# A change to a kernel

A Trainium2 kernel in raw Bass. Each change is traced through the code before it is run; then its result is given, and at the end why.

## The inputs

From the reference program:

~~~python
kernel_name = 'mk_seq_preln_d1_jaxref_r8_45be99'
~~~

The reference program's inputs, by name, type and shape:

~~~text
L0_attn_x: float32 [4, 512, 256]
L0_attn_Wq: float32 [256, 2048]
L0_attn_Wk: float32 [256, 512]
L0_attn_Wv: float32 [256, 512]
L0_attn_Wo: float32 [2048, 256]
L0_attn_gq: float32 [128]
L0_attn_gk: float32 [128]
L0_ffn_w_router: float32 [8, 256]
L0_ffn_wg: float32 [8, 640, 256]
L0_ffn_wu: float32 [8, 640, 256]
L0_ffn_wd: float32 [8, 256, 640]
L0_ffn_sg: float32 [2, 640, 256]
L0_ffn_su: float32 [2, 640, 256]
L0_ffn_sd: float32 [2, 256, 640]
~~~

## The kernel

This version passes the check below. Parts that the changes do not touch are left out, as marked.

~~~python
import concourse.bass as bass
from concourse import mybir
from contextlib import ExitStack
from math import sqrt
F32 = mybir.dt.float32
F32R = mybir.dt.float32r
ALU = mybir.AluOpType
ACT = mybir.ActivationFunctionType
AX = mybir.AxisListType
P = 128
BATCH, SEQ, HID = 4, 512, 256
HEADS, KV, D = 16, 4, 128
GROUP = HEADS // KV
QT = SEQ // P
KT = HID // P
TILES = BATCH * QT
GW = GROUP * D
STEPS = QT * KV
LAG = 2
RAW = 6
# ... lines 21 to 36 stand in the diff
        def sb(name, shape, dt=F32):
            return ctx.enter_context(nc.sbuf_tensor(name, shape, dt))
        def bank(name):
            return ctx.enter_context(nc.psum_tensor(name, [P, 512], F32))
        def sem(name):
            return ctx.enter_context(nc.semaphore(name))
        def f32(ap):
            return ap.bitcast(F32)
        KV_COLS, ALL_COLS = 2 * KV * D, (2 * KV + HEADS) * D
        w_hi, w_lo = sb("w_hi", [P, KT, ALL_COLS], F32R), sb("w_lo", [P, KT, ALL_COLS], F32R)
        wo_hi, wo_lo = sb("wo_hi", [P, HEADS, HID], F32R), sb("wo_lo", [P, HEADS, HID], F32R)
        kT_hi, kT_lo = sb("kT_hi", [P, KV, SEQ], F32R), sb("kT_lo", [P, KV, SEQ], F32R)
        v_hi, v_lo = sb("v_hi", [P, QT, KV * D], F32R), sb("v_lo", [P, QT, KV * D], F32R)
        x_tok = sb("x_tok", [P, QT, HID])
        xn = sb("xn", [P, HID])
        xnT_hi, xnT_lo = sb("xnT_hi", [P, 2, HID], F32R), sb("xnT_lo", [P, 2, HID], F32R)
        k_tok, kn = sb("k_tok", [P, KV * D]), sb("kn", [P, KV * D])
        q_tok = sb("q_tok", [P, 2, GW])
# ... lines 55 to 67 stand in the diff
        rq, rstd = sb("rq", [P, KV + 1, GROUP]), sb("rstd", [P, 2])
        rowmax, nbias = sb("rowmax", [P, STEPS, GROUP]), sb("nbias", [P, STEPS, GROUP])
        rowsum, rinv = sb("rowsum", [P, STEPS, GROUP]), sb("rinv", [P, STEPS, GROUP])
        raw = probs[:, :, :, :].rearrange("p a h s -> p (a h s)").rearrange("p (r c) -> p r c", r=RAW)
        shared = [bank("shared0"), bank("shared1")]
        scores = [bank("scores0"), bank("scores1"), bank("scores2")]
        flip = [bank("flip0"), bank("flip1")]
        mixed = bank("mixed")
        s_const, s_zero = sem("s_const"), sem("s_zero")
# ... lines 77 to 83 stand in the diff
        s_xnT, s_kT, s_v, s_qT = sem("s_xnT"), sem("s_kT"), sem("s_v"), sem("s_qT")
        s_sq, s_ssq, s_rms_eps, s_rms = sem("s_sq"), sem("s_ssq"), sem("s_rms_eps"), sem("s_rms")
        s_kn = sem("s_kn")
        s_scores, s_max, s_nbias, s_exp, s_rinv, s_probs = (
            sem("s_scores"), sem("s_max"), sem("s_nbias"), sem("s_exp"), sem("s_rinv"), sem("s_probs"))
        s_flip, s_pT_hi, s_pT = sem("s_flip"), sem("s_pT_hi"), sem("s_pT")
# ... lines 90 to 99 stand in the diff
                return w_hi[:, k, c:c + 1024], w_lo[:, k, c:c + 1024]
            h = (n - 6) * 4
            return (wo_hi[:, h:h + 4, :].rearrange("p h n -> p (h n)"),
                    wo_lo[:, h:h + 4, :].rearrange("p h n -> p (h n)"))
        @block.sync
        def _(sp):
            for free in s_stored:
                sp.sem_inc(free, 32)
            for i in range(QT):
                sp.dma_start(x_tok[:, i, :], x[i * P:(i + 1) * P, :]).then_inc(s_x[i], 16)
# ... lines 110 to 148 left out
        def _(pool):
# ... lines 150 to 160 left out
            pool.affine_select(out=diagonal, in_=diagonal, compare_op=ALU.is_ge, fill=NEG,
                               base=0, pattern=[[-1, P]], channel_multiplier=1).then_inc(s_const, 1)
            def layernorm_scale(n):
                pool.wait_ge(s_eps, n)
                pool.tensor_tensor(rstd[:, 0:1], mv_eps[:, 0:1], power[:, 0:1], ALU.pow).then_inc(s_rstd, 1)
            def rms_scale(slot, n):
                pool.wait_ge(s_rms_eps, n)
                pool.tensor_tensor(rq[:, slot, :], ssq_eps[:, :], power[:, :], ALU.pow).then_inc(s_rms, 1)
            layernorm_scale(1)
# ... lines 170 to 219 stand in the diff
                elif kind == "V":
                    nc.scalar.activation(v_hi[:, i, :], src[:, :], ACT.Copy).then_inc(s_hi, 1)
                elif kind == "QT":
                    nc.scalar.activation(qT_hi[:, g % 2, :], src[:, :], ACT.Copy).then_inc(s_hi, 1)
                elif kind == "KT":
# ... lines 225 to 296 stand in the diff
            def split_weights(n):
                dve.wait_ge(s_w_hi, n + 1)
                high, lo_ = piece_parts(n)
                low(lo_, raw[:, n % RAW, :], high, s_w_lo)
            def layernorm_stats(src, n):
                nc.vector.bn_stats(stats[:, :], src).then_inc(s_bn, 1)
                dve.wait_ge(s_bn, n)
                hold()
                nc.vector.bn_aggr(mv[:, 0:2], stats[:, :]).then_inc(s_var, 1)
                dve.wait_ge(s_var, n)
                nc.vector.tensor_scalar(mv_eps[:, 0:1], mv[:, 1:2], 1e-5, None, ALU.add).then_inc(s_eps, 1)
            def layernorm_apply(out_, src, n, sem_):
                dve.wait_ge(s_rstd, n)
                nc.vector.tensor_scalar(out_, src, mv[:, 0:1], rstd[:, 0:1],
                                        ALU.subtract, ALU.mult).then_inc(sem_, 1)
            def sum_squares(slot, parity, n):
                dve.wait_ge(s_sq, n)
                nc.vector.tensor_reduce(ssq[:, slot, :],
# ... lines 315 to 325 stand in the diff
                                        k_tok[:, :].rearrange("p (g d) -> p g d", d=D),
                                        rq[:, KV, :].unsqueeze(2).to_broadcast([P, KV, D]),
                                        ALU.mult).then_inc(s_kn, 1)
            def fill(kind, i, g, n, parity, hi):
                src = shared[parity]
                if kind in ("K", "Q"):
                    dve.wait_ge(s_fill, n + 1)
                    tok = k_tok[:, :] if kind == "K" else q_tok[:, g % 2, :]
                    nc.vector.tensor_copy(tok, src[:, :]).then_inc(s_drain, 1)
                    return
                dve.wait_ge(s_hi, hi)
                if kind == "XT":
                    low(xnT_lo[:, i % 2, :], src[:, 0:HID], xnT_hi[:, i % 2, :], s_drain)
                elif kind == "V":
                    low(v_lo[:, i, :], src[:, :], v_hi[:, i, :], s_drain)
                elif kind == "QT":
                    low(qT_lo[:, g % 2, :], src[:, :], qT_hi[:, g % 2, :], s_drain)
                elif kind == "KT":
                    s = i % QT * P
                    nc.vector.scalar_tensor_tensor(
# ... lines 346 to 352 stand in the diff
            nc.vector.scalar_tensor_tensor(out=gscale[:, :], in0=gains[:, 0:1], scalar=1.0 / sqrt(D),
                                           in1=gains[:, 1:2], op0=ALU.mult, op1=ALU.mult).then_inc(s_gscale, 1)
            dve.wait_ge(s_gscale, 1)
            dve.wait_ge(s_x[0], 16)
            layernorm_stats(x_tok[:, 0, :], 1)
            dve.wait_ge(s_const, 8)
# ... lines 359 to 471 stand in the diff
                nc.tensor.matmul(out_, a_lo, b_hi, start=first, stop=False)
                nc.tensor.matmul(out_, a_hi, b_lo, start=False, stop=False)
                return nc.tensor.matmul(out_, a_hi, b_hi, start=False, stop=last)
            def project(out_, parity, c):
                for k in range(KT):
                    last = product(out_, xnT_hi[:, parity, k * P:(k + 1) * P], xnT_lo[:, parity, k * P:(k + 1) * P],
                                   w_hi[:, k, c:c + 512], w_lo[:, k, c:c + 512], k == 0, k == KT - 1)
                return last
            def turn(out_, src, tiles):
# ... lines 481 to 493 stand in the diff
                elif kind == "Q":
                    last = project(to, i % 2, KV_COLS + g * GW)
                elif kind == "KT":
                    pe.wait_ge(s_kn, tile)
                    last = turn(to, kn, KV)
# ... lines 499 to 588 stand in the diff
ROWS = BT * P
PAIRS = [(0, 2), (2, 2), (4, 1)]
PAIR_AT = [0, 2 * KT * 2 * P, 2 * KT * 4 * P]
DOWN_AT = 2 * KT * INNER
WCOLS = DOWN_AT + IT * HID
LAST_AT = WCOLS - HID
PIECE_AT = PAIR_AT + [DOWN_AT, LAST_AT, WCOLS]
PIECES_E = len(PIECE_AT) - 1
META = EXPERTS + 1
WIDE = HID + META
SHARED, SHARED_BLOCKS = 2, BATCH * SEQ // ROWS
TOP = 2
BLOCKS = TOP * BATCH * SEQ // ROWS + EXPERTS - 1
# ... lines 602 to 610 left out
    for first, count in PAIRS:
        cols = slice(first * P, (first + count) * P)
# ... lines 613 to 615 left out
def build_experts(nc, packed, wr, out, x2_dram, x2n_dram, slots_dram):
    ctx = ExitStack()
    with ctx:
        def sb(name, shape, dt=F32):
            return ctx.enter_context(nc.sbuf_tensor(name, shape, dt))
        def bank(name):
            return ctx.enter_context(nc.psum_tensor(name, [P, 512], F32))
        def sem(name):
            return ctx.enter_context(nc.semaphore(name))
        def f32(ap):
            return ap.bitcast(F32)
# ... lines 627 to 637 left out
        before, ones = sb("before", [P, P]), sb("ones", [P, P])
        wr_sb = sb("wr_sb", [P, KT, EXPERTS])
        wr_hi, wr_lo = sb("wr_hi", [P, KT, EXPERTS], F32R), sb("wr_lo", [P, KT, EXPERTS], F32R)
        TE = [P, TILES, EXPERTS]
        score, first_of, second_of = sb("score", TE), sb("first_of", TE), sb("second_of", TE)
        tmp, count, place = sb("tmp", TE), sb("count", TE), sb("place", TE)
# ... lines 644 to 647 left out
        slot_f, slot = sb("slot_f", [P, TOP, TILES]), sb("slot", [P, TOP, TILES], mybir.dt.int32)
# ... lines 649 to 680 left out
        s_w_hi, s_w = sem("e_w_hi"), sem("e_w")
# ... lines 682 to 685 left out
        s_y, s_res, s_stored = sem("e_y"), sem("e_res"), sem("e_stored")
# ... lines 687 to 894 left out
            def step(ins):
                steps[0] += 1
                ins.then_inc(s_rt, 1)
                dve.wait_ge(s_rt, steps[0])
            def low(out_, src, hi, s):
                nc.vector.tensor_tensor(out_, src, f32(hi), ALU.subtract).then_inc(s, 1)
# ... lines 901 to 1087 left out
            def product(out_, a_hi, a_lo, b_hi, b_lo, first, last):
                nc.tensor.matmul(out_, a_lo, b_hi, start=first, stop=False)
                nc.tensor.matmul(out_, a_hi, b_lo, start=False, stop=False)
                return nc.tensor.matmul(out_, a_hi, b_hi, start=False, stop=last)
# ... lines 1092 to 1220 left out
    def scratch(name, rows, columns=HID):
# ... lines 1222 to 1231 left out
    x2, x2n, slots = scratch("x2_dram", tokens), scratch("x2n_dram", tokens), scratch("slots_dram", BLOCKS * ROWS, WIDE)
# ... lines 1233 to 1236 left out
~~~

## The check

Each version is built for the chip and then run in the instruction-level simulator with its race detector on. The run must end, and the outputs must be finite and agree with the reference within bounds. A version can fail by a data race, a semaphore race, a deadlock, NaN or inf, wrong values, a read of memory that it has not written, or a refusal by the build. The simulator fills memory that was never written with NaN and refuses most reads of bytes that still belong to an earlier tile.

## Change 1, to the kernel above

~~~diff
--- before.py
+++ after.py
@@ -21,16 +21,46 @@
 NEG = -1.0e30
 def lookahead(i, g):
     if g == 0:
-        return [("V", i, 0), ("Q", i, 2), ("QT", i, 1)]
+        return ([("V", i, 0)] if i else []) + [("Q", i, 2), ("QT", i, 1)]
     if g == 1:
         return [("XT", i + 1, 0), ("Q", i, 3), ("QT", i, 2)]
     if g == 2:
-        first = [("WO", i - 1, 0)] if i else []
-        return first + [("K", i + 1, 0), ("Q", i + 1, 0), ("QT", i, 3)]
+        return [("WO", i - 1, 0)] + ([] if i else [("V", i, 0)]) + [("K", i + 1, 0), ("Q", i + 1, 0), ("QT", i, 3)]
     return [("KT", i + 1, 0), ("Q", i + 1, 1), ("QT", i + 1, 0)]
 FIRST_FILLS = [("XT", 0, 0), ("K", 0, 0), ("Q", 0, 0), ("KT", 0, 0), ("Q", 0, 1), ("QT", 0, 0)]
-FILLS = 1 + sum(len(lookahead(i, g)) for i in range(QT) for g in range(KV))
-PT_FILLS = KV * QT * (QT + 1) // 2
+NFIRST = len(FIRST_FILLS)
+HIGH_FILLS = ("XT", "V", "QT", "KT")
+def fills_before(u, kinds=("XT", "V", "QT", "KT", "K", "Q", "WO")):
+    return sum(kind in kinds for v in range(u) for kind, _, _ in lookahead(v // KV, v % KV))
+def flips_before(u):
+    return sum(v // KV + 1 for v in range(u))
+FILLS, HIGHS, SQUARES, FLIPS = fills_before(STEPS), fills_before(STEPS, HIGH_FILLS), fills_before(STEPS, ("K", "Q")), flips_before(STEPS)
+NORMS = 2 * QT
+assert FILLS % 2 == 0 and FLIPS % 2 == 0
+HIGHS0, SQUARES0, NORMS0 = 3, 3, 1
+PEEL = LAG + 1
+def count(batch, per_batch, within):
+    reg, after = batch
+    return reg * per_batch + after * per_batch + within
+def before_step(batch, u, back):
+    reg, after = batch
+    if u >= back:
+        return batch, u - back
+    if isinstance(reg, int) and reg + after == 0:
+        return None
+    return (reg, after - 1), u - back + STEPS
+def all_steps(engine, step):
+    for u in range(PEEL):
+        step((0, 0), u)
+    with engine.Fori(0, BATCH - 1) as b:
+        for u in range(PEEL, STEPS):
+            step((b, 0), u)
+        for u in range(PEEL):
+            step((b, 1), u)
+    for u in range(PEEL, STEPS):
+        step((0, BATCH - 1), u)
+def norms_before(u):
+    return (u + 1) // 2
 def build_attention(nc, x, wq, wk, wv, wo, gq, gk, x_next, x2_dram, x2n_dram, slots_dram, out):
     ctx = ExitStack()
     with ctx:
@@ -55,13 +85,15 @@
         squares = sb("squares", [P, 2, GW])
         qT_hi, qT_lo = sb("qT_hi", [P, 2, GW], F32R), sb("qT_lo", [P, 2, GW], F32R)
         probs = sb("probs", [P, LAG + 1, GROUP, SEQ])
+        probs_first = sb("probs_first", [P, GROUP, P])
         pT_hi, pT_lo = sb("pT_hi", [P, QT, GW], F32R), sb("pT_lo", [P, QT, GW], F32R)
         oT_hi, oT_lo = sb("oT_hi", [P, HEADS * P], F32R), sb("oT_lo", [P, HEADS * P], F32R)
-        x2, x2n = sb("x2", [P, 2, HID]), sb("x2n", [P, 2, HID])
+        rows_out = sb("rows_out", [P, 4 * HID])
+        x2, x2n = (rows_out[:, c:c + 2 * HID].rearrange("p (t n) -> p t n", n=HID) for c in (0, 2 * HID))
         ident, mask = sb("ident", [P, P]), sb("mask", [P, SEQ])
         power = sb("power", [P, GROUP])
         gains, gscale = sb("gains", [P, 2]), sb("gscale", [P, 1])
-        empty = sb("empty", [P, BT, WIDE])
+        empty = rows_out[:, 0:BT * WIDE].rearrange("p (a n) -> p a n", a=BT)
         junk = sb("junk", [P, 96])
         stats, mv, mv_eps = sb("stats", [P, 6]), sb("mv", [P, 4]), sb("mv_eps", [P, 2])
         ssq, ssq_eps = sb("ssq", [P, KV + 1, GROUP]), sb("ssq_eps", [P, GROUP])
@@ -77,7 +109,7 @@
         s_x = [sem(f"s_x{i}") for i in range(QT)]
         s_raw = [sem(f"s_raw{i}") for i in range(RAW)]
         s_gain, s_gscale = sem("s_gain"), sem("s_gscale")
-        s_w_hi, s_w_lo = sem("s_w_hi"), sem("s_w_lo")
+        s_w_hi, s_w_lo, s_wo_lo = sem("s_w_hi"), sem("s_w_lo"), sem("s_wo_lo")
         s_bn, s_var, s_eps, s_rstd, s_xn = sem("s_bn"), sem("s_var"), sem("s_eps"), sem("s_rstd"), sem("s_xn")
         s_fill, s_drain = sem("s_fill"), sem("s_drain")
         s_hi = sem("s_hi")
@@ -90,10 +122,11 @@
         s_mixed, s_oT_hi, s_oT = sem("s_mixed"), sem("s_oT_hi"), sem("s_oT")
         s_x2n, s_stored = sem("s_x2n"), [sem("s_stored0"), sem("s_stored1")]
         CREDIT = 4
-        NFIRST = len(FIRST_FILLS)
-        STAT = 5 * QT
+        def probs_of(u, h):
+            n_keys = (u // KV + 1) * P
+            return probs[:, (u - 1) % (LAG + 1), h, 0:n_keys] if u else probs_first[:, h, :]
         block = ctx.enter_context(nc.Block())
-        PIECES = 10
+        PIECES, POOL_PIECES = 10, 6
         def piece_parts(n):
             if n < 6:
                 k, c = n % 2, n // 2 * 1024
@@ -170,50 +203,37 @@
             rms_scale(KV, 1)
             rms_scale(0, 2)
             rms_scale(1, 3)
+            for n in range(POOL_PIECES, PIECES):
+                pool.wait_ge(s_w_hi, n + 1)
+                high, lo_ = piece_parts(n)
+                pool.tensor_tensor(lo_, raw[:, n % RAW, :], f32(high), ALU.subtract).then_inc(s_wo_lo, 1)
             with pool.Fori(0, BATCH) as b:
-                ln, st = 1, 3
                 def small_scales(u):
-                    nonlocal ln, st
                     i, g = u // KV, u % KV
-                    if g == 0 or (g == 2 and i > 0):
-                        ln += 1
-                        layernorm_scale(b * 2 * QT + ln)
+                    squares_now = b * SQUARES + SQUARES0 + fills_before(u, ("K", "Q"))
+                    if g % 2 == 0:
+                        layernorm_scale(b * NORMS + NORMS0 + norms_before(u) + 1)
                     if g == 2:
-                        st += 1
-                        rms_scale(KV, b * STAT + st)
-                    st += 1
-                    rms_scale((g + 2) % KV, b * STAT + st)
-                for i in range(QT):
-                    for g in range(KV):
-                        u = i * KV + g
-                        n_keys = (i + 1) * P
-                        if u:
-                            small_scales(u - 1)
-                        for h in range(GROUP):
-                            if h % 2 == 0:
-                                pool.wait_ge(s_rinv, b * 2 * STEPS + 2 * u + h // 2 + 1)
-                            row = probs[:, u % (LAG + 1), h, 0:n_keys]
-                            scale = rinv[:, u, h:h + 1].to_broadcast([P, n_keys])
-                            pool.tensor_tensor(row, row, scale, ALU.mult).then_inc(s_probs, 1)
+                        rms_scale(KV, squares_now + 1)
+                    rms_scale((g + 2) % KV, squares_now + 1 + (g == 2))
+                for u in range(STEPS):
+                    if u:
+                        small_scales(u - 1)
+                    for h in range(GROUP):
+                        if h % 2 == 0:
+                            pool.wait_ge(s_rinv, b * 2 * STEPS + 2 * u + h // 2 + 1)
+                        row = probs_of(u, h)
+                        scale = rinv[:, u, h:h + 1].to_broadcast([P, (u // KV + 1) * P])
+                        pool.tensor_tensor(row, row, scale, ALU.mult).then_inc(s_probs, 1)
                 small_scales(STEPS - 1)
-                ln += 1
-                layernorm_scale(b * 2 * QT + ln)
+            layernorm_scale(BATCH * NORMS + NORMS0 + 1)
         @block.scalar
         def _(act):
             def split_weights(n):
                 act.wait_ge(s_raw[n % RAW], 32 * (n // RAW + 1))
                 nc.scalar.activation(piece_parts(n)[0], raw[:, n % RAW, :], ACT.Copy).then_inc(s_w_hi, 1)
-            def fill(kind, i, g, n, sq):
-                src = shared[n_of[0] % 2]
-                if kind in ("K", "Q"):
-                    tok = k_tok[:, :] if kind == "K" else q_tok[:, g % 2, :]
-                    act.wait_ge(s_drain, n + 1)
-                    if sq is not None:
-                        act.wait_ge(s_ssq, sq - 1)
-                    nc.scalar.activation(squares[:, n_of[1] % 2, :], tok, ACT.Square).then_inc(s_sq, 1)
-                    return
-                if kind == "WO":
-                    return
+            def fill(kind, i, g, n, parity):
+                src = shared[parity]
                 act.wait_ge(s_fill, n + 1)
                 if kind == "XT":
                     nc.scalar.activation(xnT_hi[:, i % 2, :], src[:, 0:HID], ACT.Copy).then_inc(s_hi, 1)
@@ -225,72 +245,78 @@
                     s = i % QT * P
                     nc.scalar.activation(kT_hi[:, :, s:s + P], src[:, :].rearrange("p (g k) -> p g k", g=KV),
                                          ACT.Copy, scale=gscale[:, 0:1]).then_inc(s_hi, 1)
-            n_of = [0, 0]
+            def square(kind, g, n, squared, parity):
+                tok = k_tok[:, :] if kind == "K" else q_tok[:, g % 2, :]
+                act.wait_ge(s_drain, n + 1)
+                if not isinstance(squared, int) or squared >= 2:
+                    act.wait_ge(s_ssq, squared - 1)
+                nc.scalar.activation(squares[:, parity, :], tok, ACT.Square).then_inc(s_sq, 1)
             for n in range(4):
                 split_weights(n)
             act.wait_ge(s_gscale, 1)
+            squared = 0
             for n, (kind, i, g) in enumerate(FIRST_FILLS):
-                n_of[0] = n
-                fill(kind, i, g, n, n_of[1] if n_of[1] >= 2 else None)
-                n_of[1] += kind in ("K", "Q")
-            for n in range(4, PIECES):
+                if kind in HIGH_FILLS:
+                    fill(kind, i, g, n, n % 2)
+                else:
+                    square(kind, g, n, squared, squared % 2)
+                    squared += 1
+                if n == 2:
+                    split_weights(4)
+                if n == 4:
+                    split_weights(5)
+            for n in range(POOL_PIECES, PIECES):
                 split_weights(n)
-            with act.Fori(0, BATCH) as b:
-                n, sq, t = NFIRST, 3, 0
-                def flip_hi(j):
-                    nonlocal t
-                    t += 1
-                    act.wait_ge(s_flip, b * PT_FILLS + t)
-                    nc.scalar.activation(pT_hi[:, j, :], flip[(t - 1) % 2][:, :], ACT.Copy).then_inc(s_pT_hi, 1)
-                def exps(u, pair):
-                    n_keys = (u // KV + 1) * P
-                    act.wait_ge(s_nbias, b * 2 * STEPS + 2 * u + pair + 1)
-                    for h in (2 * pair, 2 * pair + 1):
-                        row = probs[:, u % (LAG + 1), h, 0:n_keys]
-                        nc.scalar.activation(row, row, ACT.Exp, bias=nbias[:, u, h:h + 1],
-                                             scale=rq[:, u % KV, h:h + 1],
-                                             accum_out=rowsum[:, u, h:h + 1]).then_inc(s_exp, 1)
-                def mixed_hi(u):
-                    act.wait_ge(s_mixed, b * STEPS + u + 1)
-                    g = u % KV
-                    nc.scalar.activation(oT_hi[:, g * GW:(g + 1) * GW], mixed[:, :],
-                                         ACT.Copy).then_inc(s_oT_hi, 1)
-                for i in range(QT):
-                    for g in range(KV):
-                        u = i * KV + g
-                        keys = (u - LAG) // KV + 1
-                        exps(u, 0)
-                        for j in range(min(2, keys)):
-                            flip_hi(j)
-                        todo = lookahead(i, g)
-                        if todo[0][0] in ("K", "Q", "WO"):
-                            exps(u, 1)
-                        later = []
-                        for m, (kind, ti, tg) in enumerate(todo):
-                            if kind in ("K", "Q"):
-                                later.append((kind, ti, tg, n))
-                            else:
-                                n_of[0] = n
-                                fill(kind, ti, tg, b * FILLS + n, None)
-                            n += 1
-                            if m == 0 and kind not in ("K", "Q", "WO"):
-                                exps(u, 1)
-                        for j in range(2, keys):
-                            flip_hi(j)
-                        for kind, ti, tg, at in later:
-                            n_of[1] = sq
-                            fill(kind, ti, tg, b * FILLS + at, b * STAT + sq)
-                            sq += 1
-                        if u >= LAG:
-                            mixed_hi(u - LAG)
-                for u in range(STEPS - LAG, STEPS):
-                    for j in range(QT):
-                        flip_hi(j)
-                    mixed_hi(u)
+            def exps(batch, u, pair):
+                act.wait_ge(s_nbias, count(batch, 2 * STEPS, 2 * u + pair + 1))
+                for h in (2 * pair, 2 * pair + 1):
+                    row = probs_of(u, h)
+                    nc.scalar.activation(row, row, ACT.Exp, bias=nbias[:, u, h:h + 1],
+                                         scale=rq[:, u % KV, h:h + 1],
+                                         accum_out=rowsum[:, u, h:h + 1]).then_inc(s_exp, 1)
+            def flip_hi(batch, u, j):
+                t = flips_before(u) + j
+                act.wait_ge(s_flip, count(batch, FLIPS, t + 1))
+                nc.scalar.activation(pT_hi[:, j, :], flip[t % 2][:, :], ACT.Copy).then_inc(s_pT_hi, 1)
+            def mixed_hi(batch, u):
+                act.wait_ge(s_mixed, count(batch, STEPS, u + 1))
+                g = u % KV
+                nc.scalar.activation(oT_hi[:, g * GW:(g + 1) * GW], mixed[:, :], ACT.Copy).then_inc(s_oT_hi, 1)
+            def step(batch, u):
+                mixing = before_step(batch, u, LAG)
+                keys = mixing[1] // KV + 1 if mixing else 0
+                exps(batch, u, 0)
+                for j in range(min(2, keys)):
+                    flip_hi(*mixing, j)
+                todo = lookahead(u // KV, u % KV)
+                if todo[0][0] not in HIGH_FILLS:
+                    exps(batch, u, 1)
+                for m, (kind, i, g) in enumerate(todo):
+                    n = NFIRST + fills_before(u) + m
+                    if kind in HIGH_FILLS:
+                        fill(kind, i, g, count(batch, FILLS, n), n % 2)
+                    if m == 0 and kind in HIGH_FILLS:
+                        exps(batch, u, 1)
+                for j in range(2, keys):
+                    flip_hi(*mixing, j)
+                squared = SQUARES0 + fills_before(u, ("K", "Q"))
+                for m, (kind, i, g) in enumerate(todo):
+                    if kind in ("K", "Q"):
+                        square(kind, g, count(batch, FILLS, NFIRST + fills_before(u) + m),
+                               count(batch, SQUARES, squared), squared % 2)
+                        squared += 1
+                if mixing:
+                    mixed_hi(*mixing)
+            all_steps(act, step)
+            for u in range(STEPS - LAG, STEPS):
+                for j in range(QT):
+                    flip_hi((0, BATCH - 1), u, j)
+                mixed_hi((0, BATCH - 1), u)
         @block.vector
         def _(dve):
+            holds = [0]
             def hold():
-                nc.vector.memset(junk[0:1, holds[0]:holds[0] + 1], 0.0)
+                nc.vector.memset(junk[0:1, holds[0] % 96:holds[0] % 96 + 1], 0.0)
                 holds[0] += 1
             def low(out_, src, high, sem_):
                 nc.vector.tensor_tensor(out_, src, f32(high), ALU.subtract).then_inc(sem_, 1)
@@ -315,11 +341,10 @@
                                         squares[:, parity, :].rearrange("p (h d) -> p h d", d=D),
                                         AX.X, ALU.add).then_inc(s_ssq, 1)
                 dve.wait_ge(s_ssq, n)
-                if n_rms[0]:
+                if not isinstance(n, int) or n > 1:
                     dve.wait_ge(s_rms, n - 1)
                 nc.vector.tensor_scalar(ssq_eps[:, :], ssq[:, slot, :], 1.0 / D, 1e-6,
                                         ALU.mult, ALU.add).then_inc(s_rms_eps, 1)
-                n_rms[0] = 1
             def normalise_keys(n_stat, n):
                 dve.wait_ge(s_rms, n_stat)
                 nc.vector.tensor_tensor(kn[:, :].rearrange("p (g d) -> p g d", d=D),
@@ -346,7 +371,6 @@
                         out=kT_lo[:, :, s:s + P], in0=src[:, :].rearrange("p (g k) -> p g k", g=KV),
                         scalar=gscale[:, 0:1], in1=f32(kT_hi[:, :, s:s + P]),
                         op0=ALU.mult, op1=ALU.subtract).then_inc(s_drain, 1)
-            n_rms, holds = [0], [0]
             for s_ring in (s_max, s_pT, s_oT):
                 dve.sem_inc(s_ring, CREDIT)
             dve.wait_ge(s_gain, 32)
@@ -359,113 +383,120 @@
             layernorm_apply(xn[:, :], x_tok[:, 0, :], 1, s_xn)
             for n in range(4):
                 split_weights(n)
-            hi, sq = 0, 0
+            highs, squared = 0, 0
             for n, (kind, i, g) in enumerate(FIRST_FILLS):
-                hi += kind in ("XT", "QT", "KT")
-                fill(kind, i, g, n, n % 2, hi)
+                highs += kind in HIGH_FILLS
+                fill(kind, i, g, n, n % 2, highs)
                 if kind in ("K", "Q"):
-                    sq += 1
-                    sum_squares(KV if kind == "K" else g, (sq - 1) % 2, sq)
+                    squared += 1
+                    sum_squares(KV if kind == "K" else g, (squared - 1) % 2, squared)
                     if kind == "K":
                         normalise_keys(1, 1)
-            for n in range(4, PIECES):
-                split_weights(n)
-            with dve.Fori(0, BATCH) as b:
-                n, hi, sq, t, ln = NFIRST, 3, 3, 0, 1
-                def row_max(u, h):
-                    n_keys, p = (u // KV + 1) * P, u * GROUP + h
-                    dve.wait_ge(s_scores, b * GROUP * STEPS + p + 1)
+                if n == 2:
+                    split_weights(4)
+                if n == 4:
+                    split_weights(5)
+            dve.wait_ge(s_wo_lo, PIECES - POOL_PIECES)
+            def row_max(batch, u, h):
+                n_keys, p = (u // KV + 1) * P, u * GROUP + h
+                dve.wait_ge(s_scores, count(batch, GROUP * STEPS, p + 1))
+                hold()
+                nc.vector.tensor_tensor_reduce(
+                    out=probs_of(u, h), in0=scores[p % 3][:, 0:n_keys],
+                    in1=mask[:, SEQ - n_keys:SEQ], scale=1.0, scalar=-3.0e38, op0=ALU.add, op1=ALU.max,
+                    accum_out=rowmax[:, u, h:h + 1]).then_inc(s_max, 1)
+            def exp_bias(batch, u, pair):
+                cols = slice(2 * pair, 2 * pair + 2)
+                dve.wait_ge(s_max, count(batch, GROUP * STEPS, CREDIT + u * GROUP + 2 * pair + 2))
+                if pair == 0:
+                    dve.wait_ge(s_rms, count(batch, SQUARES, 2 + u + u // KV))
+                nc.vector.scalar_tensor_tensor(
+                    out=nbias[:, u, cols], in0=rowmax[:, u, cols], scalar=-1.0,
+                    in1=rq[:, u % KV, cols], op0=ALU.mult, op1=ALU.mult).then_inc(s_nbias, 1)
+            def row_inverse(batch, u, pair):
+                cols = slice(2 * pair, 2 * pair + 2)
+                dve.wait_ge(s_exp, count(batch, GROUP * STEPS, u * GROUP + 2 * pair + 2))
+                nc.vector.reciprocal(rinv[:, u, cols], rowsum[:, u, cols]).then_inc(s_rinv, 1)
+            def flip_low(batch, u, j):
+                t = flips_before(u) + j
+                dve.wait_ge(s_pT_hi, count(batch, FLIPS, t + 1))
+                low(pT_lo[:, j, :], flip[t % 2][:, :], pT_hi[:, j, :], s_pT)
+            def mixed_low(batch, u):
+                g = u % KV
+                dve.wait_ge(s_oT_hi, count(batch, STEPS, u + 1))
+                low(oT_lo[:, g * GW:(g + 1) * GW], mixed[:, :], oT_hi[:, g * GW:(g + 1) * GW], s_oT)
+            def residual(batch, i, n, parity, norm):
+                dve.wait_ge(s_fill, n + 1)
+                dve.wait_ge(s_zero, 3 * 16)
+                dve.wait_ge(s_stored[i % 2], count(batch, QT * 16, (i // 2 + 1) * 32))
+                nc.vector.tensor_tensor(x2[:, i % 2, :], shared[parity][:, 0:HID], x_tok[:, i, :],
+                                        ALU.add).then_inc(s_drain, 1)
+                dve.wait_ge(s_drain, n + 1)
+                hold()
+                layernorm_stats(x2[:, i % 2, :], norm)
+            def step(batch, u):
+                i, g = u // KV, u % KV
+                mixing, mixed_ = before_step(batch, u, LAG), before_step(batch, u, LAG + 1)
+                keys = mixing[1] // KV + 1 if mixing else 0
+                finished = before_step(batch, u, KV)
+                norm = NORMS0 + norms_before(u)
+                row_max(batch, u, 0)
+                row_max(batch, u, 1)
+                exp_bias(batch, u, 0)
+                if mixed_:
+                    mixed_low(*mixed_)
+                row_max(batch, u, 2)
+                row_max(batch, u, 3)
+                exp_bias(batch, u, 1)
+                if g == 1:
+                    layernorm_apply(xn[:, :], x_tok[:, (i + 1) % QT, :], count(batch, NORMS, norm), s_xn)
+                if g == 3:
+                    if finished:
+                        layernorm_apply(x2n[:, (i - 1) % 2, :], x2[:, (i - 1) % 2, :],
+                                        count(batch, NORMS, norm), s_x2n)
+                    normalise_keys(count(batch, SQUARES, SQUARES0 + fills_before(u, ("K", "Q"))),
+                                   count(batch, QT, i + 2))
+                row_inverse(batch, u, 0)
+                for j in range(min(2, keys)):
+                    flip_low(*mixing, j)
+                sums, highs = [], HIGHS0 + fills_before(u, HIGH_FILLS)
+                squared = SQUARES0 + fills_before(u, ("K", "Q"))
+                for m, (kind, ti, tg) in enumerate(lookahead(i, g)):
+                    n = NFIRST + fills_before(u) + m
+                    at = count(batch, FILLS, n)
+                    if kind == "WO" and finished:
+                        residual(finished[0], ti % QT, at, n % 2, count(batch, NORMS, norm + 1))
+                    elif kind == "WO":
+                        dve.wait_ge(s_drain, at)
+                        dve.sem_inc(s_drain, 1)
+                        dve.sem_inc(s_eps, 1)
+                    else:
+                        highs += kind in HIGH_FILLS
+                        fill(kind, ti, tg, at, n % 2, count(batch, HIGHS, highs))
+                    if m == 0:
+                        row_inverse(batch, u, 1)
+                    if kind in ("K", "Q"):
+                        squared += 1
+                        sums.append((KV if kind == "K" else tg, (squared - 1) % 2, count(batch, SQUARES, squared)))
+                for j in range(2, keys):
+                    flip_low(*mixing, j)
+                for slot, parity, at in sums:
+                    sum_squares(slot, parity, at)
+                if g == 0:
+                    nx = (i + 1) % QT
+                    dve.wait_ge(s_x[nx], count(batch, 16, 16 + (16 if i + 1 == QT else 0)))
                     hold()
-                    nc.vector.tensor_tensor_reduce(
-                        out=probs[:, u % (LAG + 1), h, 0:n_keys], in0=scores[p % 3][:, 0:n_keys],
-                        in1=mask[:, SEQ - n_keys:SEQ], scale=1.0, scalar=-3.0e38, op0=ALU.add, op1=ALU.max,
-                        accum_out=rowmax[:, u, h:h + 1]).then_inc(s_max, 1)
-                def exp_bias(u, pair):
-                    cols = slice(2 * pair, 2 * pair + 2)
-                    dve.wait_ge(s_max, b * GROUP * STEPS + CREDIT + u * GROUP + 2 * pair + 2)
-                    if pair == 0:
-                        dve.wait_ge(s_rms, b * STAT + rms_before(u))
-                    nc.vector.scalar_tensor_tensor(
-                        out=nbias[:, u, cols], in0=rowmax[:, u, cols], scalar=-1.0,
-                        in1=rq[:, u % KV, cols], op0=ALU.mult, op1=ALU.mult).then_inc(s_nbias, 1)
-                def rms_before(u):
-                    return 2 + u + u // KV
-                def row_inverse(u, pair):
-                    cols = slice(2 * pair, 2 * pair + 2)
-                    dve.wait_ge(s_exp, b * GROUP * STEPS + u * GROUP + 2 * pair + 2)
-                    nc.vector.reciprocal(rinv[:, u, cols], rowsum[:, u, cols]).then_inc(s_rinv, 1)
-                def flip_low(j):
-                    nonlocal t
-                    t += 1
-                    dve.wait_ge(s_pT_hi, b * PT_FILLS + t)
-                    low(pT_lo[:, j, :], flip[(t - 1) % 2][:, :], pT_hi[:, j, :], s_pT)
-                def mixed_low(u):
-                    g = u % KV
-                    dve.wait_ge(s_oT_hi, b * STEPS + u + 1)
-                    low(oT_lo[:, g * GW:(g + 1) * GW], mixed[:, :], oT_hi[:, g * GW:(g + 1) * GW], s_oT)
-                def residual(i, n, parity):
-                    nonlocal ln
-                    dve.wait_ge(s_fill, n + 1)
-                    dve.wait_ge(s_stored[i % 2], b * QT * 16 + (i // 2 + 1) * 32)
-                    nc.vector.tensor_tensor(x2[:, i % 2, :], shared[parity][:, 0:HID], x_tok[:, i, :],
-                                            ALU.add).then_inc(s_drain, 1)
-                    dve.wait_ge(s_drain, n + 1)
-                    hold()
-                    ln += 1
-                    layernorm_stats(x2[:, i % 2, :], b * 2 * QT + ln)
-                for i in range(QT):
-                    for g in range(KV):
-                        u = i * KV + g
-                        keys = (u - LAG) // KV + 1
-                        row_max(u, 0)
-                        row_max(u, 1)
-                        exp_bias(u, 0)
-                        if u > LAG:
-                            mixed_low(u - LAG - 1)
-                        row_max(u, 2)
-                        row_max(u, 3)
-                        exp_bias(u, 1)
-                        if g == 1:
-                            layernorm_apply(xn[:, :], x_tok[:, (i + 1) % QT, :], b * 2 * QT + ln, s_xn)
-                        if g == 3 and i > 0:
-                            layernorm_apply(x2n[:, (i - 1) % 2, :], x2[:, (i - 1) % 2, :],
-                                            b * 2 * QT + ln, s_x2n)
-                        if g == 3:
-                            normalise_keys(b * STAT + sq, b * QT + i + 2)
-                        row_inverse(u, 0)
-                        for j in range(min(2, keys)):
-                            flip_low(j)
-                        rms, inverted = [], False
-                        for kind, ti, tg in lookahead(i, g):
-                            hi += kind in ("XT", "V", "QT", "KT")
-                            if kind == "WO":
-                                residual(ti, b * FILLS + n, n % 2)
-                            else:
-                                fill(kind, ti, tg, b * FILLS + n, n % 2, b * 7 * QT + hi)
-                            n += 1
-                            if not inverted:
-                                row_inverse(u, 1)
-                                inverted = True
-                            if kind in ("K", "Q"):
-                                sq += 1
-                                rms.append((KV if kind == "K" else tg, (sq - 1) % 2, b * STAT + sq))
-                        for j in range(2, keys):
-                            flip_low(j)
-                        for slot, parity, count in rms:
-                            sum_squares(slot, parity, count)
-                        if g == 0:
-                            ln += 1
-                            nx = (i + 1) % QT
-                            dve.wait_ge(s_x[nx], b * 16 + 16 + (16 if i + 1 == QT else 0))
-                            hold()
-                            layernorm_stats(x_tok[:, nx, :], b * 2 * QT + ln)
-                mixed_low(STEPS - LAG - 1)
-                for u in range(STEPS - LAG, STEPS):
-                    for j in range(QT):
-                        flip_low(j)
-                    mixed_low(u)
-                residual(QT - 1, b * FILLS + n, n % 2)
-                layernorm_apply(x2n[:, (QT - 1) % 2, :], x2[:, (QT - 1) % 2, :], b * 2 * QT + ln, s_x2n)
+                    layernorm_stats(x_tok[:, nx, :], count(batch, NORMS, norm + 1))
+            all_steps(dve, step)
+            final = (0, BATCH - 1)
+            mixed_low(final, STEPS - LAG - 1)
+            for u in range(STEPS - LAG, STEPS):
+                for j in range(QT):
+                    flip_low(final, u, j)
+                mixed_low(final, u)
+            norm = BATCH * NORMS + NORMS0 + 1
+            residual(final, QT - 1, NFIRST + BATCH * FILLS, NFIRST % 2, norm)
+            layernorm_apply(x2n[:, (QT - 1) % 2, :], x2[:, (QT - 1) % 2, :], norm, s_x2n)
         @block.tensor
         def _(pe):
             def product(out_, a_hi, a_lo, b_hi, b_lo, first, last):
@@ -481,13 +512,13 @@
                 for j in range(tiles):
                     last = nc.tensor.transpose(out_[:, j * P:(j + 1) * P], src[:, j * P:(j + 1) * P], ident[:, :])
                 return last
-            def fill(kind, i, g, parity, tile):
+            def fill(kind, i, g, parity, tile, xt_drained):
                 to = shared[parity][:, :]
                 if kind == "XT":
                     pe.wait_ge(s_xn, tile)
                     last = turn(to, xn, KT)
                 elif kind == "K":
-                    pe.wait_ge(s_drain, n_xt[0])
+                    pe.wait_ge(s_drain, xt_drained)
                     last = project(to, i % 2, 0)
                 elif kind == "V":
                     last = project(to, i % 2, KV * D)
@@ -499,90 +530,88 @@
                 elif kind == "QT":
                     last = turn(to, q_tok[:, g % 2, :], GROUP)
                 last.then_inc(s_fill, 1)
-            n_xt = [0]
             pe.wait_ge(s_const, 8)
             for n, (kind, i, g) in enumerate(FIRST_FILLS):
                 if n >= 2:
                     pe.wait_ge(s_drain, n - 1)
                 if kind == "K":
                     pe.wait_ge(s_w_lo, 2)
-                    n_xt[0] = 1
                 if kind == "Q":
                     pe.wait_ge(s_w_lo, 4)
-                fill(kind, i, g, n % 2, 1)
-            pe.wait_ge(s_w_lo, PIECES)
-            with pe.Fori(0, BATCH) as b:
-                n, t = NFIRST, 0
-                def scores_of(u, h):
-                    i, g = u // KV, u % KV
-                    n_keys, p = (i + 1) * P, u * GROUP + h
-                    to = scores[p % 3][:, 0:n_keys]
-                    if h == 0:
-                        pe.wait_ge(s_drain, b * FILLS + drained_before(u))
-                    before = p - 3 if p >= 3 else {0: -1, 1: -3, 2: -2}[p]
-                    pe.wait_ge(s_max, b * GROUP * STEPS + CREDIT + before + 1)
-                    cols = slice(h * P, (h + 1) * P)
-                    product(to, qT_hi[:, g % 2, cols], qT_lo[:, g % 2, cols],
-                            kT_hi[:, g, 0:n_keys], kT_lo[:, g, 0:n_keys], True, True).then_inc(s_scores, 1)
-                def drained_before(u):
-                    return NFIRST + sum(len(lookahead(v // KV, v % KV)) for v in range(u))
-                def flip_tile(u, j):
-                    nonlocal t
-                    if j == 0:
-                        pe.wait_ge(s_probs, b * GROUP * STEPS + (u + 1) * GROUP)
-                    pe.wait_ge(s_pT, b * PT_FILLS + CREDIT + t - 1)
-                    for h in range(GROUP):
-                        last = nc.tensor.transpose(flip[t % 2][:, h * P:(h + 1) * P],
-                                                   probs[:, u % (LAG + 1), h, j * P:(j + 1) * P], ident[:, :])
-                    last.then_inc(s_flip, 1)
-                    t += 1
-                def mix(u, j, flips):
-                    i, g = u // KV, u % KV
-                    if j == 0:
-                        pe.wait_ge(s_oT, b * STEPS + CREDIT + u)
-                    pe.wait_ge(s_pT, b * PT_FILLS + CREDIT + flips)
-                    cols = slice(g * D, (g + 1) * D)
-                    last = product(mixed[:, :], v_hi[:, j, cols], v_lo[:, j, cols],
-                                   pT_hi[:, j, :], pT_lo[:, j, :], j == 0, j == i)
-                    if j == i:
-                        last.then_inc(s_mixed, 1)
-                def attend(u, first):
-                    for j in range(u // KV + 1):
-                        if j + 2 <= u // KV:
-                            flip_tile(u, j + 2)
-                        mix(u, j, first + j + 1)
-                def project_out(i, n, parity):
-                    pe.wait_ge(s_drain, n - 1)
-                    pe.wait_ge(s_oT, b * STEPS + CREDIT + (i + 1) * KV)
-                    for h in range(HEADS):
-                        rows = slice(h * P, (h + 1) * P)
-                        last = product(shared[parity][:, 0:HID], oT_hi[:, rows], oT_lo[:, rows],
-                                       wo_hi[:, h, :], wo_lo[:, h, :], h == 0, h == HEADS - 1)
-                    last.then_inc(s_fill, 1)
-                for i in range(QT):
-                    for g in range(KV):
-                        u = i * KV + g
-                        for h in range(GROUP):
-                            scores_of(u, h)
-                        first = t
-                        for j in range(min(2, (u - LAG) // KV + 1)):
-                            flip_tile(u - LAG, j)
-                        for kind, ti, tg in lookahead(i, g):
-                            if kind == "WO":
-                                project_out(ti, b * FILLS + n, n % 2)
-                            else:
-                                pe.wait_ge(s_drain, b * FILLS + n - 1)
-                                n_xt[0] = b * FILLS + n - 2
-                                fill(kind, ti, tg, n % 2, b * QT + ti + 1)
-                            n += 1
-                        if u >= LAG:
-                            attend(u - LAG, first)
-                for u in range(STEPS - LAG, STEPS):
-                    first = t
-                    flip_tile(u, 0)
-                    flip_tile(u, 1)
-                    attend(u, first)
-                project_out(QT - 1, b * FILLS + n, n % 2)
+                fill(kind, i, g, n % 2, 1, 1)
+            pe.wait_ge(s_w_lo, POOL_PIECES)
+            def scores_of(batch, u, h):
+                g = u % KV
+                n_keys, p = (u // KV + 1) * P, u * GROUP + h
+                to = scores[p % 3][:, 0:n_keys]
+                if h == 0:
+                    pe.wait_ge(s_drain, count(batch, FILLS, NFIRST + fills_before(u)))
+                user = p - 3 if p >= 3 else {0: -1, 1: -3, 2: -2}[p]
+                pe.wait_ge(s_max, count(batch, GROUP * STEPS, CREDIT + user + 1))
+                cols = slice(h * P, (h + 1) * P)
+                product(to, qT_hi[:, g % 2, cols], qT_lo[:, g % 2, cols],
+                        kT_hi[:, g, 0:n_keys], kT_lo[:, g, 0:n_keys], True, True).then_inc(s_scores, 1)
+            def flip_tile(batch, u, j):
+                t = flips_before(u) + j
+                if j == 0:
+                    pe.wait_ge(s_probs, count(batch, GROUP * STEPS, (u + 1) * GROUP))
+                pe.wait_ge(s_pT, count(batch, FLIPS, CREDIT + t - 1))
+                for h in range(GROUP):
+                    last = nc.tensor.transpose(flip[t % 2][:, h * P:(h + 1) * P],
+                                               probs_of(u, h)[:, j * P:(j + 1) * P], ident[:, :])
+                last.then_inc(s_flip, 1)
+            def mix(batch, u, j):
+                i, g = u // KV, u % KV
+                if j == 0:
+                    pe.wait_ge(s_oT, count(batch, STEPS, CREDIT + u))
+                pe.wait_ge(s_pT, count(batch, FLIPS, CREDIT + flips_before(u) + j + 1))
+                cols = slice(g * D, (g + 1) * D)
+                last = product(mixed[:, :], v_hi[:, j, cols], v_lo[:, j, cols],
+                               pT_hi[:, j, :], pT_lo[:, j, :], j == 0, j == i)
+                if j == i:
+                    last.then_inc(s_mixed, 1)
+            def attend(batch, u):
+                for j in range(u // KV + 1):
+                    if j + 2 <= u // KV:
+                        flip_tile(batch, u, j + 2)
+                    mix(batch, u, j)
+            def project_out(batch, i, n, parity):
+                pe.wait_ge(s_drain, n - 1)
+                pe.wait_ge(s_oT, count(batch, STEPS, CREDIT + (i + 1) * KV))
+                for h in range(HEADS):
+                    rows = slice(h * P, (h + 1) * P)
+                    last = product(shared[parity][:, 0:HID], oT_hi[:, rows], oT_lo[:, rows],
+                                   wo_hi[:, h, :], wo_lo[:, h, :], h == 0, h == HEADS - 1)
+                last.then_inc(s_fill, 1)
+            def step(batch, u):
+                i, g = u // KV, u % KV
+                mixing, finished = before_step(batch, u, LAG), before_step(batch, u, KV)
+                for h in range(GROUP):
+                    scores_of(batch, u, h)
+                if mixing:
+                    for j in range(min(2, mixing[1] // KV + 1)):
+                        flip_tile(*mixing, j)
+                for m, (kind, ti, tg) in enumerate(lookahead(i, g)):
+                    n = NFIRST + fills_before(u) + m
+                    at = count(batch, FILLS, n)
+                    if kind == "WO" and finished:
+                        project_out(finished[0], ti % QT, at, n % 2)
+                    elif kind == "WO":
+                        pe.wait_ge(s_fill, at)
+                        pe.sem_inc(s_fill, 1)
+                    else:
+                        pe.wait_ge(s_drain, count(batch, FILLS, n - 1))
+                        fill(kind, ti, tg, n % 2, count(batch, QT, ti + 1),
+                             count(batch, FILLS, n - 2))
+                if mixing:
+                    attend(*mixing)
+            all_steps(pe, step)
+            final = (0, BATCH - 1)
+            for u in range(STEPS - LAG, STEPS):
+                flip_tile(final, u, 0)
+                flip_tile(final, u, 1)
+                attend(final, u)
+            project_out(final, QT - 1, NFIRST + BATCH * FILLS, NFIRST % 2)
 EXPERTS, INNER = 8, 640
 IT = INNER // P
 BT = 2
~~~

### Trace

1. Hunks in order.
- `lookahead`: V(0) moves from u=0 to u=2, and `("WO", i - 1, 0)` is now present at every g==2, i=0 included. New helpers: `count`, `before_step`, `all_steps`, `norms_before`, with PEEL=3.
- Buffers: `probs_first` added; `x2`, `x2n` and `empty` become views of `rows_out`.
- Semaphores: `s_wo_lo` added; `probs_of` added; POOL_PIECES=6.
- Pool: it splits the low parts of pieces 6 to 9; the counts of `small_scales` are recast, and it calls `layernorm_scale` on every even g.
- Scalar: `square` separated from `fill`; the loop becomes `all_steps`.
- Vector: the body is recast with `batch` tuples; a dummy WO branch does `sem_inc` on `s_drain` and `s_eps`.
- Tensor: the same recast; a dummy WO branch does `sem_inc` on `s_fill`.

2. Space. `probs_first` is 4·128·4 = 2048 B per partition. `rows_out` is 4096 B, the same as old `x2` plus `x2n` (2048 each). The old `empty` of 2·265·4 = 2120 B is gone. The net is -72 B, so the total does not grow.

3. Aliasing of `empty` on `rows_out`: columns 0..529 cover `x2` and 18 columns of `x2n`. Does a residual overwrite zeros still being stored? `dve.wait_ge(s_zero, 3 * 16)` stands in `residual` before the write of `x2`, and the `x2n` write follows it on the same queue. The zero stores themselves are in left-out lines, which cannot be checked here.

4. Raw pieces against `probs`. `raw` cuts 6144 columns into six pieces of 1024. Pieces 6..9 use slots 0..3, which are columns 0..4095. Step u=0 writes `probs_first`; u=1 writes `probs[:, 0]`. Before any `row_max`, Vector does `dve.wait_ge(s_wo_lo, 4)`. Pool makes those increments after reading raw and after waiting for `s_w_hi` up to 10, so Scalar's reads are finished too. This also places `wo_lo` before the first real `project_out`, because scores at later steps wait on `s_max`.

5. Fill totals. i=0: 2+3+5+3 = 13. i>0: 3+3+4+3 = 13. FILLS=52, even. Flips: 4·(1+2+3+4) = 40, even. Highs per batch: 28. Squares: 20, with K four times and Q sixteen. Bank parities `n % 2` and `t % 2` therefore hold from batch to batch.

6. V(0) at u=2: does `mix(0, 0)` read `v_lo` too soon? With base = 6+2+3 = 11, the order is WO n=11, V n=12, K n=13, Q n=14, QT n=15. PE waits `s_drain` ≥ 14 before QT, and V's drain is the 13th. `attend` comes after QT on PE. Closed.

7. Dummy WO at u=2 of the first batch. `before_step((0,0), 2, 4)`: u < back, `reg` is the int 0 and the sum is 0, so it returns None; `finished` is false. PE waits `s_fill` ≥ 11 and adds one. Vector waits `s_drain` ≥ 11, adds one, and adds one to `s_eps`. Can the `s_eps` increment overtake an earlier one? The second `s_eps` comes from u=0; at u=1 `layernorm_apply` waited `s_rstd` ≥ 2, which needs `s_eps` ≥ 2. So it goes 2 to 3 in order. The drain wait also covers the u=1 apply's read of `rstd`, since Vector's queue is strict FIFO and the three u=1 drains follow the apply.

8. Does Pool finish its dummy `layernorm_scale(3)` read of `mv_eps` before the next write? At u=3 Vector waits `s_rms` ≥ 3+4 = 7, and Pool issues that rms scale after the layernorm scale. Pool's completion order across those two is not settled by the queue's issue order alone: the Trainium skill's "GPSIMD Engine Reference" page says its eight cores are not synchronised between instructions. However, an instruction's semaphore is raised only when all eight cores are done, and each core works through instructions in turn, so rms completion implies the earlier one was read.

9. The norm counters now. `norms_before(u) = (u+1)//2` counts a norm at every even u, the dummy included. `layernorm_stats(src, n)` contains three counted semaphores:
`nc.vector.bn_stats(...).then_inc(s_bn, 1)`, `dve.wait_ge(s_bn, n)`;
`nc.vector.bn_aggr(...).then_inc(s_var, 1)`, `dve.wait_ge(s_var, n)`;
then `.then_inc(s_eps, 1)`.
The dummy raises only `s_eps`. Does anything raise `s_bn` and `s_var` in its place?

10. By hand.
- Start: `layernorm_stats(x_tok[:, 0, :], 1)`: `s_bn`=1, wait 1.
- u=0: norm=1, n=2: `s_bn`=2, wait 2.
- u=2: dummy: `s_bn` stays 2, `s_var` stays 2, `s_eps`=3.
- u=4 (first trip of the Fori, batch (b,0) with b=0): norm = 1 + norms_before(4) = 3, and n = `count(batch, 8, 4)` = 4. `bn_stats` takes `s_bn` to 3, then `dve.wait_ge(s_bn, 4)`.
Vector stands at this wait, and the next increment of `s_bn` is on Vector behind it.

11. Could a left-out line supply the missing increment? The old code waited for `b * 2 * QT + ln` with exactly one `bn_stats` per `ln` step (at old u=4, ln=3 and the third `bn_stats`). The omitted lines are unchanged, and a stray extra increment would have broken that exact count. The initial `for s_ring in (s_max, s_pT, s_oT)` credits do not include `s_bn` either.

12. Does Vector get as far as u=4? At u=3 `finished` is None, so x2n apply is skipped. `normalise_keys` waits `s_rms` ≥ 7, and Pool's `small_scales(2)` produces 6 and 7: `squares_now` = 3+2 = 5. Its `layernorm_scale(0+1+1+1 = 3)` is met by the dummy's `s_eps`. `exp_bias` at u=3 waits for 2+3+0 = 5, met. `s_x[1]` and `s_x[2]` are waited at 16. Progress to u=4 is unobstructed in the printed lines.

13. Remaining places, briefly. The first drained real residual is u=6, never reached. In `square`, the first two calls skip the `s_ssq` wait and the third waits for 1, which is right for two parities. `hold` indexes modulo 96, within `junk`. The new Pool `tensor_tensor` reads and writes SBUF only. Nothing earlier gives a wrong order or an unwritten read.

14. Weighing: the counting of `s_bn` falls one short on every schedule, at u=4 of the first batch, before any real `residual` runs. The other engines then starve: PE runs out of maxima, Scalar out of `s_nbias`, Pool out of `s_eps`. The forecast is a deadlock, on Vector's `wait_ge(s_bn, 4)` with the semaphore at 3.

Verdict before the run: it deadlocks (chance of passing: 3 in 100).

### Result

The version read memory that it had not written, or went out of bounds.

~~~text
RuntimeError: Attempt to read data for sbuf tensor rows_out (id: 30) accessed memory that's partially uninitialized
~~~

## Trying a fix

The message refuses a read of `rows_out` that covers unwritten elements; it names neither instruction nor columns. The first real `residual` is at u=6, and step 10 of the trace stops Vector at u=4, so nothing has written `x2` or `x2n`. What is read is most likely `empty`, now 530 columns of a 1024-column row. Its fill and zero stores are left out; likely one relies on `empty` being a tensor with 530-element rows, which the aliasing line broke. The repair must give `empty` its own tensor again without growing SBUF. Restoring `x2` and `x2n` too, and placing the 512-column `probs_first`, whose uses are all printed, over `empty` after the `s_zero` wait does both. The dummy WO must also raise `s_bn` and `s_var`, or u=4 waits for 4 with 3.

~~~diff
--- before.py
+++ after.py
@@ -86,13 +86,12 @@
         qT_hi, qT_lo = sb("qT_hi", [P, 2, GW], F32R), sb("qT_lo", [P, 2, GW], F32R)
         probs = sb("probs", [P, LAG + 1, GROUP, SEQ])
-        probs_first = sb("probs_first", [P, GROUP, P])
         pT_hi, pT_lo = sb("pT_hi", [P, QT, GW], F32R), sb("pT_lo", [P, QT, GW], F32R)
         oT_hi, oT_lo = sb("oT_hi", [P, HEADS * P], F32R), sb("oT_lo", [P, HEADS * P], F32R)
-        rows_out = sb("rows_out", [P, 4 * HID])
-        x2, x2n = (rows_out[:, c:c + 2 * HID].rearrange("p (t n) -> p t n", n=HID) for c in (0, 2 * HID))
+        x2, x2n = sb("x2", [P, 2, HID]), sb("x2n", [P, 2, HID])
         ident, mask = sb("ident", [P, P]), sb("mask", [P, SEQ])
         power = sb("power", [P, GROUP])
         gains, gscale = sb("gains", [P, 2]), sb("gscale", [P, 1])
-        empty = rows_out[:, 0:BT * WIDE].rearrange("p (a n) -> p a n", a=BT)
+        empty = sb("empty", [P, BT, WIDE])
+        probs_first = empty[:, :, :].rearrange("p a n -> p (a n)")[:, 0:GW].rearrange("p (h s) -> p h s", s=P)
         junk = sb("junk", [P, 96])
         stats, mv, mv_eps = sb("stats", [P, 6]), sb("mv", [P, 4]), sb("mv_eps", [P, 2])
@@ -398,4 +397,5 @@
                     split_weights(5)
             dve.wait_ge(s_wo_lo, PIECES - POOL_PIECES)
+            dve.wait_ge(s_zero, 3 * 16)
             def row_max(batch, u, h):
                 n_keys, p = (u // KV + 1) * P, u * GROUP + h
@@ -428,5 +428,4 @@
             def residual(batch, i, n, parity, norm):
                 dve.wait_ge(s_fill, n + 1)
-                dve.wait_ge(s_zero, 3 * 16)
                 dve.wait_ge(s_stored[i % 2], count(batch, QT * 16, (i // 2 + 1) * 32))
                 nc.vector.tensor_tensor(x2[:, i % 2, :], shared[parity][:, 0:HID], x_tok[:, i, :],
@@ -470,4 +469,6 @@
                         dve.wait_ge(s_drain, at)
                         dve.sem_inc(s_drain, 1)
+                        dve.sem_inc(s_bn, 1)
+                        dve.sem_inc(s_var, 1)
                         dve.sem_inc(s_eps, 1)
                     else:
~~~

`rows_out` is gone, and every left-out line sees `empty`, `x2` and `x2n` as in the passing version. The buffers concerned total 6216 B per partition, as before the change. The first `row_max` follows the 48 counts of `s_zero`, so no zero store is overwritten. At u=4 `s_bn` and `s_var` reach 4. The risks are left-out zero stores that depend on later Vector work, left-out counts that the dummy norm shifts, and the unawaited dummy `s_rstd`. Chance of passing: 72 in 100.

The patched version read memory that it had not written, or went out of bounds.

~~~text
RuntimeError: Attempt to read data for sbuf tensor x2 (id: 29) accessed memory that's uninitialized
~~~

### A second try, on top of the first

The first try's cause was wrong: `empty` as a view was sound, and only its `s_bn` and `s_var` credits were needed. Unaliased, `x2` now shows as wholly unwritten. `PEEL = LAG + 1` is 3, so u=3 first runs inside the Fori with batch `(b, 0)`. There `before_step(batch, 3, 4)` sees a register, skips the None test and returns step 15 of batch b-1, even at b=0. Vector applies the norm to `x2[:, 1, :]`, which the dummy WO never wrote, and raises `s_x2n`. In the first run that slot held the zeros of `empty`; likely the left-out store then read `x2n[:, 0, :]`, where only 18 columns were written. Every step that looks back KV steps must be peeled, so PEEL has to be KV, 4, which also covers LAG + 1. The aliasing lines return.

~~~diff
--- before.py
+++ after.py
@@ -39,5 +39,5 @@
 assert FILLS % 2 == 0 and FLIPS % 2 == 0
 HIGHS0, SQUARES0, NORMS0 = 3, 3, 1
-PEEL = LAG + 1
+PEEL = max(LAG + 1, KV)
 def count(batch, per_batch, within):
     reg, after = batch
@@ -88,10 +88,11 @@
         pT_hi, pT_lo = sb("pT_hi", [P, QT, GW], F32R), sb("pT_lo", [P, QT, GW], F32R)
         oT_hi, oT_lo = sb("oT_hi", [P, HEADS * P], F32R), sb("oT_lo", [P, HEADS * P], F32R)
-        x2, x2n = sb("x2", [P, 2, HID]), sb("x2n", [P, 2, HID])
+        rows_out = sb("rows_out", [P, 4 * HID])
+        x2, x2n = (rows_out[:, c:c + 2 * HID].rearrange("p (t n) -> p t n", n=HID) for c in (0, 2 * HID))
         ident, mask = sb("ident", [P, P]), sb("mask", [P, SEQ])
         power = sb("power", [P, GROUP])
         gains, gscale = sb("gains", [P, 2]), sb("gscale", [P, 1])
-        empty = sb("empty", [P, BT, WIDE])
-        probs_first = empty[:, :, :].rearrange("p a n -> p (a n)")[:, 0:GW].rearrange("p (h s) -> p h s", s=P)
+        probs_first = sb("probs_first", [P, GROUP, P])
+        empty = rows_out[:, 0:BT * WIDE].rearrange("p (a n) -> p a n", a=BT)
         junk = sb("junk", [P, 96])
         stats, mv, mv_eps = sb("stats", [P, 6]), sb("mv", [P, 4]), sb("mv_eps", [P, 2])
@@ -397,5 +398,4 @@
                     split_weights(5)
             dve.wait_ge(s_wo_lo, PIECES - POOL_PIECES)
-            dve.wait_ge(s_zero, 3 * 16)
             def row_max(batch, u, h):
                 n_keys, p = (u // KV + 1) * P, u * GROUP + h
@@ -428,4 +428,5 @@
             def residual(batch, i, n, parity, norm):
                 dve.wait_ge(s_fill, n + 1)
+                dve.wait_ge(s_zero, 3 * 16)
                 dve.wait_ge(s_stored[i % 2], count(batch, QT * 16, (i // 2 + 1) * 32))
                 nc.vector.tensor_tensor(x2[:, i % 2, :], shared[parity][:, 0:HID], x_tok[:, i, :],
~~~

With four peeled steps, u=3 of the first batch gets None and applies nothing. Inside the loop u starts at 4, where looking back four steps stays in the same batch; the steps after it look into a batch that exists. So `s_x2n` rises once per real residual, and u=4 finds `s_bn` and `s_var` at 4. The buffers are those that already built. The later batches have not run yet, so a count or a race there is the remaining risk. Chance of passing: 84 in 100.

The patched version passed the check.

The run, which was not on a chip, confirms the new `PEEL` and the `s_bn` and `s_var` increments together; those increments were never tested alone. The patch cures the faults and keeps the change. Try 1 guessed at left-out lines, and its "nothing has written `x2` or `x2n`" is false: the u=3 apply writes `x2n[:, 1, :]`. Try 1's "unawaited dummy `s_rstd`" is false for its version too: there the u=3 apply still runs and waits for `s_rstd` at 3. That the first message came from a store of `x2n[:, 0, :]` stays inferred, because the stores are left out. Try 2's "Every step that looks back KV steps must be peeled" is too wide: only u below KV.

## Why change 1 failed

A Python test on a register batch cannot tell the first trip from later ones, so where such a test decides whether work is skipped, every first-batch step whose look back passes the batch's start has to be peeled with an integer batch. The old `i > 0` guard protected the apply. Second rule: a dummy must raise every semaphore whose later waits count it, here `s_bn` and `s_var` as well as `s_eps`; `s_x2n`, which counts only real results, must not rise. On a chip (not run) zeros or stale bytes would be normalised and `s_x2n` would rise one count early, so the harm is real.

The trace in hindsight. Step 12 is false: "At u=3 `finished` is None, so x2n apply is skipped." It carried step 7's result for `(0, 0)` over to u=3 without asking which batch tuple u=3 receives. Step 10 rightly places u=4 in the first trip of the `Fori`, but `for u in range(PEEL, STEPS)` starts at 3, so u=3 is in that trip as well. Evaluating `before_step((b, 0), 3, 4)` would have shown `(b, -1)` and 15.

Step 13's "Nothing earlier gives a wrong order or an unwritten read" falls with it. So does step 3's claim that the `x2n` write follows the `s_zero` wait in `residual`: the apply at u=3 comes before any `residual`. Step 14's forecast of a deadlock names a fault that lies behind this one.

The `s_bn` shortage of steps 9 to 11 holds on recount: value 3 against a wait for 4 at u=4. It is a second fault, met later in Vector's order, and no run shows it by itself. The patched version raises `s_bn` and `s_var` beside `s_eps`. Its skipped apply at u=3 carries no `s_rstd` wait; the `s_rms` wait of step 8 orders Pool's dummy read of `mv_eps` before the next write.

To carry over. When a loop is peeled so that a Python test can skip first-batch work, evaluate the test at the first step left inside the register loop, for every look-back distance used; here the peel must reach the largest, `KV`.
